# Expert FFN phase: turning the next block's rows ahead of the second matmul, with a double-buffered transposed input and a peeled last turn

A Trainium2 kernel in raw Bass, reviewed for correctness before it was run.

## The reference

~~~python
import numpy as np
import jax
import jax.numpy as jnp
def _softmax(x, axis=-1):
    return jax.nn.softmax(x, axis=axis)
def _gelu(x):
    return jax.nn.gelu(x, approximate=True)
def _silu(x):
    return jax.nn.silu(x)
def _sigmoid(x):
    return jax.nn.sigmoid(x)
def _layernorm(x, axis=-1, eps=1e-05):
    m = jnp.mean(x, axis=axis, keepdims=True)
    v = jnp.var(x, axis=axis, keepdims=True)
    return (x - m) / jnp.sqrt(v + eps)
def _scatter_add(tgt, idx, src, axis=0):
    return tgt.at[idx].add(src)
def _segment_sum(src, seg, n):
    return jax.ops.segment_sum(src, seg, n)
kernel_name = 'mk_gnn_ffn_d1_gnn_r8_f3f018'
def setup_inputs(seed: int=0):
    np.random.seed(seed)
    _w = jnp.asarray
    def _rec_inputs():
        import jax
        import jax.numpy as jnp
        _gk = jax.random.key(seed)
        x = -0.0003713 + 1 * jax.random.normal(jax.random.fold_in(_gk, 1), (12500, 256), jnp.float32)
        src = jax.random.randint(jax.random.fold_in(_gk, 2), (200000,), 0, 12500, jnp.int32)
        dst = jax.random.randint(jax.random.fold_in(_gk, 3), (200000,), 0, 12500, jnp.int32)
        _o = jnp.argsort(dst, stable=True)
        src = src[_o]
        dst = dst[_o]
        edge_attr_128 = -5.16925e-05 + 1.00005 * jax.random.normal(jax.random.fold_in(_gk, 11), (200000, 128), jnp.float32)
        return (x, src, dst, edge_attr_128)
    x, src, dst, edge_attr_128 = _rec_inputs()
    def _L0_gnn_setup():
        import jax, jax.numpy as jnp
        import numpy as np
        N_NODES = 6250
        N_EDGES = 100000
        IN_DIM = 256
        OUT_DIM = 256
        HEADS = 1
        EDGE_DIM = 128
        NEG_SLOPE = 0.01
        key = jax.random.key(seed)
        ks = jax.random.split(key, 8)
        x = jax.random.normal(ks[0], (N_NODES, IN_DIM), dtype=jnp.float32)
        edge_index = jax.random.randint(ks[1], (2, N_EDGES), 0, N_NODES, dtype=jnp.int64)
        edge_attr = jax.random.normal(ks[2], (N_EDGES, EDGE_DIM), dtype=jnp.float32)
        hc = HEADS * OUT_DIM
        Wn = jax.random.normal(ks[3], (hc, IN_DIM), dtype=jnp.float32) / np.sqrt(IN_DIM)
        bn = jnp.zeros((hc,), dtype=jnp.float32)
        We = jax.random.normal(ks[4], (hc, EDGE_DIM), dtype=jnp.float32) / np.sqrt(EDGE_DIM)
        be = jnp.zeros((hc,), dtype=jnp.float32)
        attn = jax.random.normal(ks[5], (1, HEADS, OUT_DIM), dtype=jnp.float32) * np.sqrt(2.0 / (HEADS * OUT_DIM + 1))
        return {'x': x, 'edge_index': edge_index, 'edge_attr': edge_attr, 'Wn': Wn, 'bn': bn, 'We': We, 'be': be, 'attn': attn}
    _L0_gnn_all = _L0_gnn_setup()
    _L0_gnn_in = {k: v for k, v in _L0_gnn_all.items() if k in ('Wn', 'bn', 'We', 'be', 'attn')}
    del _L0_gnn_all
    def _L0_ffn_setup():
        import math
        import jax, jax.numpy as jnp
        import numpy as np
        CAPACITY_FACTOR = 1.25
        key = jax.random.key(seed)
        ks = jax.random.split(key, 5)
        B, L, D, F, E = (8, 1024, 256, 1024, 8)
        h = jax.random.normal(ks[0], (B, L, D), dtype=jnp.float32)
        gate_w = jax.random.normal(ks[1], (D, E), dtype=jnp.float32) * 0.02
        gate_b = jnp.zeros((E,), dtype=jnp.float32)
        w1 = jax.random.normal(ks[2], (E, D, F), dtype=jnp.float32) * (1.0 / math.sqrt(D))
        b1 = jnp.zeros((E, F), dtype=jnp.float32)
        w2 = jax.random.normal(ks[3], (E, F, D), dtype=jnp.float32) * (1.0 / math.sqrt(F))
        b2 = jnp.zeros((E, D), dtype=jnp.float32)
        return {'h': h, 'gate_w': gate_w, 'gate_b': gate_b, 'w1': w1, 'b1': b1, 'w2': w2, 'b2': b2}
    _L0_ffn_all = _L0_ffn_setup()
    _L0_ffn_in = {k: v for k, v in _L0_ffn_all.items() if k in ('gate_w', 'gate_b', 'w1', 'b1', 'w2', 'b2')}
    del _L0_ffn_all
    return {'x': x, 'src': src, 'dst': dst, 'edge_attr_128': edge_attr_128, 'L0_gnn_Wn': _L0_gnn_in['Wn'], 'L0_gnn_bn': _L0_gnn_in['bn'], 'L0_gnn_We': _L0_gnn_in['We'], 'L0_gnn_be': _L0_gnn_in['be'], 'L0_gnn_attn': _L0_gnn_in['attn'], 'L0_ffn_gate_w': _L0_ffn_in['gate_w'], 'L0_ffn_gate_b': _L0_ffn_in['gate_b'], 'L0_ffn_w1': _L0_ffn_in['w1'], 'L0_ffn_b1': _L0_ffn_in['b1'], 'L0_ffn_w2': _L0_ffn_in['w2'], 'L0_ffn_b2': _L0_ffn_in['b2']}
def reference(x, src, dst, edge_attr_128, L0_gnn_Wn, L0_gnn_bn, L0_gnn_We, L0_gnn_be, L0_gnn_attn, L0_ffn_gate_w, L0_ffn_gate_b, L0_ffn_w1, L0_ffn_b1, L0_ffn_w2, L0_ffn_b2):
    import jax
    import jax.numpy as jnp
    def _L0_gnn_ref(x, edge_index, edge_attr, Wn, bn, We, be, attn):
        import jax, jax.numpy as jnp
        import numpy as np
        N_NODES = 6250
        N_EDGES = 100000
        IN_DIM = 256
        OUT_DIM = 256
        HEADS = 1
        EDGE_DIM = 128
        NEG_SLOPE = 0.01
        N = x.shape[0]
        H, C = (attn.shape[1], attn.shape[2])
        src, dst = (edge_index[0], edge_index[1])
        h = x @ Wn.T + bn
        e = edge_attr @ We.T + be
        xj = h[src].reshape(-1, H, C)
        ee = e.reshape(-1, H, C)
        a = jax.nn.leaky_relu(jnp.sum((xj + ee) * attn, axis=-1), NEG_SLOPE)
        m = jax.ops.segment_max(a, dst, num_segments=N)
        a = jnp.exp(a - m[dst])
        denom = jax.ops.segment_sum(a, dst, num_segments=N)
        a = a / (denom[dst] + 1e-16)
        msg = (xj * a[..., None]).reshape(-1, H * C)
        out = jax.ops.segment_sum(msg, dst, num_segments=N)
        return jax.nn.relu(out)
    def _L0_ffn_ref(h, gate_w, gate_b, w1, b1, w2, b2):
        import math
        import jax, jax.numpy as jnp
        import numpy as np
        CAPACITY_FACTOR = 1.25
        B, L, D = h.shape
        E = gate_w.shape[1]
        T = B * L
        C = max(1, math.ceil(CAPACITY_FACTOR * T / E))
        x = h.reshape(T, D)
        logits = x @ gate_w + gate_b
        probs = jax.nn.softmax(logits, axis=-1)
        idx = jnp.argmax(probs, axis=-1)
        prb = jnp.take_along_axis(probs, idx[:, None], axis=1)[:, 0]
        one_hot = jax.nn.one_hot(idx, E, dtype=jnp.float32)
        pos = (jnp.cumsum(one_hot, axis=0) * one_hot).sum(-1).astype(jnp.int32) - 1
        kept = pos < C
        pos_safe = jnp.where(kept, pos, C)
        buf = jnp.zeros((E, C, D), dtype=h.dtype).at[idx, pos_safe].set(x, mode='drop')
        hmid = jax.nn.relu(jnp.einsum('ecd,edf->ecf', buf, w1) + b1[:, None, :])
        ybuf = jnp.einsum('ecf,efd->ecd', hmid, w2) + b2[:, None, :]
        pos_g = jnp.minimum(pos, C - 1)
        y_tok = ybuf[idx, pos_g] * (prb * kept)[:, None]
        y = y_tok.reshape(B, L, D)
        y = jnp.nan_to_num(y, nan=0.0, posinf=10000.0, neginf=-10000.0)
        return y
    edge_index = jnp.stack([src, dst])
    x = x + _L0_gnn_ref(_layernorm(x, axis=-1), edge_index, edge_attr_128, L0_gnn_Wn, L0_gnn_bn, L0_gnn_We, L0_gnn_be, L0_gnn_attn)
    x = x + _L0_ffn_ref(_layernorm(x, axis=-1)[None], L0_ffn_gate_w, L0_ffn_gate_b, L0_ffn_w1, L0_ffn_b1, L0_ffn_w2, L0_ffn_b2)[0]
    return x
_drawn_inputs = setup_inputs
def setup_inputs(seed=0):
    import zlib
    import numpy as np
    out = dict(_drawn_inputs(seed))
    spreads = {'L0_gnn_bn': (0.0, 0.1),
     'L0_gnn_be': (0.0, 0.8),
     'L0_ffn_gate_b': (0.0, 0.1),
     'L0_ffn_b1': (0.0, 0.66),
     'L0_ffn_b2': (0.0, 0.465)}
    factors = {}
    for name, (base, spread) in spreads.items():
        noise = np.random.default_rng([zlib.crc32(name.encode()), seed]).standard_normal(out[name].shape)
        drawn = base * np.exp(spread * noise) if base else spread * noise
        out[name] = jnp.asarray(drawn.astype(out[name].dtype))
    for name, factor in factors.items():
        out[name] = (out[name] * factor).astype(out[name].dtype)
    return out
~~~

## The kernel before

This version passed the check below.

Parts that the change does not touch are left out, as marked.

~~~python
from contextlib import ExitStack
import concourse.bass as bass
from concourse import mybir
F32 = mybir.dt.float32
BF16 = mybir.dt.bfloat16
I32 = mybir.dt.int32
ALU = mybir.AluOpType
ACT = mybir.ActivationFunctionType
AX = mybir.AxisListType
ds = bass.ds
P = 128
BIG = 1e30
CHUNK_STEPS = 16
SLOPE = 0.01
EPS = 1e-5
F32_MAX = 3.4028234663852886e38
def ceil_div(a, b):
    return -(-a // b)
class Sizes:
    def __init__(self, x, src, edge_attr, w1):
        self.nodes, self.dim = x.shape
        self.edges = src.shape[1]
# ... lines 23 to 46 left out
def step_tables(nc, z, src, dst, T, D):
    B, K = z.step_blocks, z.table
    pad = z.pad_edges - z.edges
    pad_node = z.node_tiles * P - 1
    with ExitStack() as ctx:
        sb = lambda name, shape, dt=F32: ctx.enter_context(nc.sbuf_tensor(name, shape, dt))
# ... lines 53 to 71 left out
        ps = ctx.enter_context(nc.psum_tensor("table_ps", [P, 4, 512], F32))
# ... lines 73 to 84 left out
        def _(sp):
# ... lines 86 to 98 left out
            with nc.allow_non_contiguous_dma(reason="one element per tile or step"):
                sp.dma_start(ends_i[:, 0, :], D["dst"][0, :].rearrange("(b q i) -> q b i", q=P, i=P)[:, :, P - 1])\
                  .then_inc(ends_loaded, 16)
                sp.wait_ge(turns_ready, 1)
                sp.dma_start(by_q(D["turns"]), ends[:, 2, :]).then_inc(turns_saved, 16)
                sp.wait_ge(turns_saved, 16)
                sp.dma_start(turns_all[:], row(D["turns"]).to_broadcast([P, K])).then_inc(turns_loaded, 16)
                sp.wait_ge(tails_ready, 1)
                sp.dma_start(by_q(D["tails"], 1), ends[:, 0, :]).then_inc(tails_saved, 16)
                sp.wait_ge(tails_saved, 16)
                sp.dma_start(before[:], by_q(D["tails"])).then_inc(before_loaded, 16)
                sp.wait_ge(small_ready, 2)
                G = CHUNK_STEPS
# ... lines 112 to 212 left out
        def _(pe):
            pe.wait_ge(pos_ready, 1)
            for b in range(B):
                for n, table in enumerate((starts, rows)):
# ... lines 217 to 219 left out
                    one = table[:, b, :] if n == 0 else table[:, 1, b, :]
                    nc.tensor.transpose(ps[:, k % 4, 0:P], one, T["ident"][:]).then_inc(turned, 1)
def weights(nc, z, Wn, bn, We, be, attn, T):
    K = z.k1
    with ExitStack() as ctx:
        sb = lambda name, shape, dt=F32: ctx.enter_context(nc.sbuf_tensor(name, shape, dt))
# ... lines 226 to 232 left out
        ps = [ctx.enter_context(nc.psum_tensor(f"weight_ps{i}", [P, 512], F32)) for i in range(6)]
# ... lines 234 to 284 left out
def behind(z, n, u, ring):
    if u >= ring:
        return n * z.turn + u - ring + 1
    return (n - 1) * z.turn + max(w for w in range(z.turn) if w % ring == u) + 1
def node_turns(engine, z, turn):
    turn(0, True)
    with engine.Fori(1, z.turns) as n:
        turn(n, False)
def node_table(nc, z, x, T, D, acc):
    K, W, U = z.k1, z.row, z.turn
    RING, HR = 3, 5
    with ExitStack() as ctx:
        sem = z.semaphore
        many = lambda name, shape: [ctx.enter_context(nc.sbuf_tensor(f"{name}{u}", shape, F32)) for u in range(U)]
# ... lines 299 to 301 left out
        zeros = ctx.enter_context(nc.sbuf_tensor("zeros", [P, 8, z.dim], F32))
        psT = [ctx.enter_context(nc.psum_tensor(f"node_psT{i}", [P, K, P], F32)) for i in range(RING)]
        psH = [ctx.enter_context(nc.psum_tensor(f"node_psH{i}", [P, 512], F32)) for i in range(HR)]
# ... lines 305 to 311 left out
        def _(sp):
            def turn(n, first, last=False):
                for u in range(U):
                    if not first:
# ... lines 316 to 333 left out
        def _(act):
            def store(n, u, last=False):
                act.wait_ge(row_ready, n * U + u + 1)
                if last:
# ... lines 338 to 341 left out
            def turn(n, first):
# ... lines 343 to 347 left out
                for u in range(U):
                    act.wait_ge(xn_turned, n * U + u + 1)
                    if not first:
                        act.wait_ge(h_ready, (n - 1) * U + u + 1)
                    nc.scalar.copy(xnT[u][:], psT[u % RING][:]).then_inc(xnT_ready, 1)
                if not first:
                    for u in range(U):
# ... lines 355 to 358 left out
            for u in range(U):
                act.wait_ge(row_saved[u], 16 * z.turns)
        @block.vector
        def _(v):
            def rows(n, first=False):
                for u in range(U):
                    v.wait_ge(h_ready, n * U + u + 1)
                    if not first:
                        v.wait_ge(row_saved[u], 16 * n)
                    nc.vector.tensor_tensor(row[u][:], psH[u % HR][:, 0:W], T["bias"][:], ALU.add).then_inc(row_ready, 1)
            def turn(n, looped=False):
                first = not looped and n == 0
                for u in range(U):
# ... lines 372 to 395 left out
        def _(pe):
            def turn(n, first):
# ... lines 398 to 405 left out
                for u in range(U):
                    pe.wait_ge(xnT_ready, n * U + u + 1)
                    if not (first and u < HR):
                        pe.wait_ge(row_ready, behind(z, n, u, HR))
                    for k in range(K):
                        last = nc.tensor.matmul(psH[u % HR][:, 0:W], xnT[u][:, k, :], T["wn"][:, k, :],
                                                start=(k == 0), stop=(k == K - 1))
                    last.then_inc(h_ready, 1)
            node_turns(pe, z, turn)
def early(c, k):
    return isinstance(c, int) and c < k
def in_threes(engine, start, end, group):
    numbered = lambda a, b: [(c % 3, c // 3, c) for c in range(a, b)]
    a, b = min(end, 3 * ceil_div(start, 3)), max(start, 3 * (end // 3))
# ... lines 420 to 428 left out
def edges(nc, z, edge_attr, T, D, acc):
    C, G, W, DC = z.chunks, CHUNK_STEPS, z.row, z.dot_chunks
    S = z.dim + 1
    RING = 4
    H = G // 2
    LEAD = z.node_tiles
    with ExitStack() as ctx:
        sb = lambda name, shape, dt=F32: ctx.enter_context(nc.sbuf_tensor(name, shape, dt))
        ps = lambda name, shape: ctx.enter_context(nc.psum_tensor(name, shape, F32))
# ... lines 438 to 541 left out
        def _(v):
# ... lines 543 to 560 left out
            def score_steps(i, n, c, columns, ahead):
                first = early(c, 1)
                def align(g0, g1):
                    if g0 == 0:
                        v.wait_ge(dots_ready, c + 1 if c_has_dots else DC)
                        if not first:
                            v.wait_ge(raw_ready, c)
# ... lines 568 to 632 left out
                def end_columns():
                    v.wait_ge(cols_ready, c + 1)
                    if not first:
                        v.wait_ge(seg_b_ready, c)
                    nc.vector.tensor_copy(cols[:], psY[0:G, 0:2]).then_inc(cols_copied, 1)
                def first_segments():
                    v.wait_ge(cols_copied, c + 1)
# ... lines 640 to 687 left out
            def load(table):
                v.load(regs, table[0:1, :])
                return ([v.snap(r, min_val=0, max_val=(z.node_tiles - 1) * W) for r in regs[0:G]],
                        [v.snap(r, min_val=0, max_val=LEAD + z.table - 1) for r in regs[G:]])
            def group(chunks, with_dots=True, with_scores=True):
                for i, n, c in chunks:
                    up = lambda by: ((i + by) % 3, n + (i + by) // 3, c + by)
# ... lines 695 to 709 left out
            in_threes(v, DC - 1, C - 1, lambda chunks: group(chunks, with_dots=False))
            in_threes(v, C - 1, C, lambda chunks: group(chunks, with_scores=False))
        @block.scalar
        def _(act):
            def exps(c):
# ... lines 715 to 719 left out
                if not early(c, 1):
                    act.wait_ge(factor_ready, c)
                nc.scalar.activation(rescale[:], psY[:, 2:3], ACT.Exp).then_inc(rescale_ready, 1)
            def probs(i, c):
                act.wait_ge(exp_cols, c + 1)
# ... lines 725 to 728 left out
            def distance(c, g):
                if not (early(c, 1) and g < RING):
                    act.wait_ge(onehot_ready, c * G + g - RING + 1)
                nc.scalar.activation(dist[:, g % RING, :], T["iota"][:], ACT.Abs, bias=T["neg_pos"][:, ds(c * G + g, 1)])\
                         .then_inc(dist_ready, 1)
            def tile(i, c, g):
                act.wait_ge(dist_ready, c * G + g + 1)
                if g == 0:
                    act.wait_ge(prob_ready, c + 1)
                    act.wait_ge(neg_ready, c + 1)
                if not (early(c, 1) and g < RING):
                    act.wait_ge(step_summed, c * G + g - RING + 1)
                nc.scalar.activation(onehot[:, g % RING, :], dist[:, g % RING, :], ACT.Relu,
                                     scale=neg_prob[i][:, g:g + 1], bias=prob[i][:, g:g + 1]).then_inc(onehot_ready, 1)
            def group(chunks, last=False):
                for i, n, c in chunks:
                    for g in range(G):
# ... lines 746 to 757 left out
            in_threes(act, 3, C - 1, group)
            in_threes(act, C - 1, C, lambda chunks: group(chunks, last=True))
        @block.tensor
        def _(pe):
            def turn_scores(c):
                pe.wait_ge(score_ready, c + 1)
                if not early(c, 1):
                    pe.wait_ge(centred_ready, c)
                nc.tensor.transpose(psA[:, 0:P], score[:], T["ident"][:]).then_inc(score_rows, 1)
            def turn_ends(c):
                pe.wait_ge(seg_ready, c + 1)
                if not early(c, 1):
                    pe.wait_ge(ends_fwd_ready, c)
                pe.sem_inc(z.passed, 1)
                nc.tensor.transpose(psX[:, 0:2 * G:2], seg[:, 0:1], T["ident"][0:G, 0:G])
                nc.tensor.transpose(psX[:, 1:2 * G:2], seg[:, P - 1:P], T["ident"][0:G, 0:G]).then_inc(ends_rows, 1)
            def turn_back(c):
                pe.wait_ge(ends_ready, c + 1)
# ... lines 776 to 780 left out
                for n in range(2):
                    nc.tensor.transpose(psY[0:G, n:n + 1], ends[:, n:2 * G:2], T["ident"][0:1, 0:1])
                nc.tensor.matmul(psY[:, 2:3], T["ones"][0:1, 0:P], rise_on[:], start=True, stop=True)\
                         .then_inc(cols_ready, 1)
            def turn_exps(c):
# ... lines 786 to 789 left out
                pe.sem_inc(z.passed, 1)
                nc.tensor.transpose(psE[:, 0:G], expd[:], T["ident"][0:G, 0:G]).then_inc(exp_cols, 1)
            def tile(i, c, g):
                pe.wait_ge(onehot_ready, c * G + g + 1)
                if not (early(c, 1) and g < RING):
                    pe.wait_ge(step_added, c * G + g - RING + 1)
                nc.tensor.matmul(sums[g % RING][:, 0:S], onehot[:, g % RING, :], rows[i][:, g, 0:S],
                                 start=True, stop=True).then_inc(step_summed, 1)
            def group(chunks, last=False):
                for i, n, c in chunks:
                    for g in range(G):
                        tile(i, c, g)
                        if not last and g == 8:
                            turn_scores(c + 1)
                        if not last and g == 9:
                            turn_ends(c + 1)
                        if not last and g == 12:
                            turn_back(c + 1)
                    if not last:
# ... lines 809 to 814 left out
            in_threes(pe, 3, C - 1, group)
            in_threes(pe, C - 1, C, lambda chunks: group(chunks, last=True))
def gate(nc, z, x, gate_w, gate_b, T, acc):
    NT, E, K, U, W = z.node_tiles, z.experts, z.k1, z.turn, z.row
    RING = 3
    x1 = lambda t: acc[:, ds(t * W, z.dim)]
    with ExitStack() as ctx:
        sb = lambda name, shape, dt=F32: ctx.enter_context(nc.sbuf_tensor(name, shape, dt))
# ... lines 823 to 830 left out
        psT = [ctx.enter_context(nc.psum_tensor(f"gate_psT{i}", [P, K, P], F32)) for i in range(RING)]
        psL = ctx.enter_context(nc.psum_tensor("gate_psL", [P, U, E], F32))
        psR = ctx.enter_context(nc.psum_tensor("route_ps", [P, 4, 512], F32))
        w_loaded, inv_ready = sem("gate_w_loaded"), sem("inv_ready")
        x_loaded, before_x = z.rows_in, 16 * z.turns
        (gnn_ready, x1_ready, stats_ready, mv_ready, std_ready, rstd_ready, mean_ready, xn_ready, xn_turned,
         xnT_ready, l_ready, logit_ready) = map(sem, (
# ... lines 838 to 846 left out
        keep = sb("route_keep", [P, E, NT])
        before, after = sb("before", [P, E, NT]), sb("after", [P, E, NT])
        place, kept, slot_f = sb("place", [P, NT]), sb("kept", [P, NT]), sb("slot_f", [P, NT])
        block = ctx.enter_context(nc.Block())
        @block.sync
        def _(sp):
            sp.dma_start(gw[:], gate_w.rearrange("(k p) e -> p k e", p=P)).then_inc(w_loaded, 16)
            sp.dma_start(gb[:], gate_b.rearrange("(a b e) -> a b e", a=1, b=1).to_broadcast([P, U, E])).then_inc(w_loaded, 16)
            def turn(n, first, last=False):
                for u in range(U):
                    if not first:
                        sp.wait_ge(x1_ready, (n - 1) * U + u + 1)
                    load_rows(sp, z, xt[u][:], x, n * U + u, last and u == U - 1, x_loaded[u])
            turn(0, True)
            with sp.Fori(1, z.turns - 1) as n:
                turn(n, False)
            turn(z.turns - 1, False, True)
        @block.scalar
        def _(act):
            def relus(n, first):
                for u in range(U):
                    if not first:
                        act.wait_ge(x1_ready, (n - 1) * U + u + 1)
                    nc.scalar.activation(gnn[u][:], x1(n * U + u), ACT.Relu, scale=inv[:, ds(n * U + u, 1)])\
                             .then_inc(gnn_ready, 1)
            def turn(n, first, last=False):
                for u in range(U):
                    act.wait_ge(mv_ready, n * U + u + 1)
# ... lines 875 to 877 left out
                if not last:
                    relus(n + 1, False)
                for u in range(U):
                    act.wait_ge(xn_turned, n * U + u + 1)
                    if not first:
                        act.wait_ge(l_ready, (n - 1) * U + u + 1)
                    nc.scalar.copy(xnT[u][:], psT[u % RING][:]).then_inc(xnT_ready, 1)
            act.wait_ge(inv_ready, 1)
            relus(0, True)
            turn(0, True)
            with act.Fori(1, z.turns - 1) as n:
                turn(n, False)
            turn(z.turns - 1, False, True)
            act.wait_ge(shifted, 1)
            nc.scalar.activation(w_b[:], w_a[:], ACT.Exp).then_inc(exped, 1)
        @block.vector
        def _(v):
# ... lines 895 to 933 left out
            node_turns(v, z, turn)
            add_bias(z.turns - 1)
            v.wait_ge(logit_ready, z.turns)
            wide = lambda t: t[:].unsqueeze(2).to_broadcast([P, NT, E])
            link(nc.vector.tensor_scalar(tri[:], T["iota"][:, 0:P], T["part"][:, 0:1], None, ALU.is_ge))
# ... lines 939 to 954 left out
            for n in range(2):
                link(nc.vector.tensor_copy(before[:, n * h:(n + 1) * h, :],
                                           psR[:, 2 + n, 0:h * NT].rearrange("p (e t) -> p e t", e=h)))
            f = lambda t: t[:].rearrange("p e t -> p (e t)")
            link(nc.vector.tensor_tensor_scan(f(after), f(keep), f(before), 0.0, ALU.mult, ALU.add))
            link(nc.vector.tensor_tensor(after[:], after[:], before[:], ALU.subtract))
            for n in range(2):
                link(nc.vector.tensor_tensor(before[:, n * h:(n + 1) * h, :], after[:, n * h:(n + 1) * h, :],
                                             psR[:, n, 0:h * NT].rearrange("p (e t) -> p e t", e=h), ALU.add))
            link(nc.vector.tensor_tensor(after[:], before[:], hot[:], ALU.mult))
            link(nc.vector.tensor_reduce(place[:], after[:].rearrange("p e t -> p t e"), AX.X, ALU.add))
            link(nc.vector.tensor_scalar(kept[:], place[:], z.capacity + 0.5, None, ALU.is_lt))
# ... lines 967 to 971 left out
            nc.vector.tensor_copy(T["slot"][:], slot_f[:])
        @block.tensor
        def _(pe):
            def turn(n, first):
                for u in range(U):
                    pe.wait_ge(xn_ready, n * U + u + 1)
                    if not (first and u < RING):
                        pe.wait_ge(xnT_ready, behind(z, n, u, RING))
                    for k in range(K):
                        last = nc.tensor.transpose(psT[u % RING][:, k, :], xn[u][:, k * P:(k + 1) * P],
                                                   T["ident"][:])
                    last.then_inc(xn_turned, 1)
                if not first:
                    pe.wait_ge(logit_ready, n)
                for u in range(U):
                    pe.wait_ge(xnT_ready, n * U + u + 1)
                    for k in range(K):
                        last = nc.tensor.matmul(psL[:, u, :], xnT[u][:, k, :], gw[:, k, :], start=(k == 0), stop=(k == K - 1))
                    last.then_inc(l_ready, 1)
            pe.wait_ge(w_loaded, 32)
# ... lines 992 to 994 left out
            for n in range(2):
                half = hot[:, n * h:(n + 1) * h, :].rearrange("p e t -> p (e t)")
                nc.tensor.matmul(psR[:, n, 0:h * NT], tri[:], half, start=True, stop=True)
                last = nc.tensor.matmul(psR[:, 2 + n, 0:h * NT], T["ones"][:, 0:P], half, start=True, stop=True)
            last.then_inc(counted, 1)
def dispatch(nc, z, T, D, x1):
    NT, U = z.node_tiles, z.turn
    with ExitStack() as ctx:
        sb = lambda name, shape, dt=F32: ctx.enter_context(nc.sbuf_tensor(name, shape, dt))
        sem = z.semaphore
        out = [sb(f"sent_row{u}", [P, z.dim]) for u in range(U)]
        idx = [sb(f"sent_idx{u}", [P, 1], I32) for u in range(U)]
        row_ready, idx_ready = sem("sent_row_ready"), sem("sent_idx_ready")
        sent = z.rows_pool
        block = ctx.enter_context(nc.Block())
        @block.vector
        def _(v):
            def turn(n, first):
                for u in range(U):
                    if not first:
                        v.wait_ge(sent[u], 16 * n)
                    t = n * U + u
                    nc.vector.tensor_scalar(out[u][:], x1[:, ds(t * z.row, z.dim)], T["mean"][:, ds(t, 1)],
                                            T["rstd"][:, ds(t, 1)], ALU.subtract, ALU.mult).then_inc(row_ready, 1)
            node_turns(v, z, turn)
        @block.gpsimd
        def _(pool):
            def turn(n, first):
                for u in range(U):
                    if not first:
                        pool.wait_ge(sent[u], 16 * n)
                    nc.gpsimd.tensor_copy(idx[u][:], T["slot"][:, ds(n * U + u, 1)]).then_inc(idx_ready, 1)
                    pool.wait_ge(idx_ready, n * U + u + 1)
                    pool.wait_ge(row_ready, n * U + u + 1)
                    pool.sem_inc(z.passed, 1)
                    pool.indirect_dma_start(D["buf"][:, :], bass.IndirectOffsetOnAxis(idx[u][:, 0:1], 0), out[u][:], None,
                                            bounds_check=z.experts * z.slots - 1, oob_is_err=False).then_inc(sent[u], 16)
            node_turns(pool, z, turn)
            for u in range(U):
                pool.wait_ge(sent[u], 16 * z.turns)
def experts(nc, z, w1, b1, w2, b2, T, D):
    E, NB, K1, K2, TB = z.experts, z.blocks, z.k1, z.k2, z.block // P
    HR = 4
    turns = E // 2
    with ExitStack() as ctx:
        sb = lambda name, shape, dt=F32: ctx.enter_context(nc.sbuf_tensor(name, shape, dt))
        sem = z.semaphore
        pair = lambda name: [sem(f"{name}{i}") for i in range(2)]
        ps = lambda name, k: [ctx.enter_context(nc.psum_tensor(f"{name}{i}", [P, 512], F32)) for i in range(k)]
        w1s = [sb(f"w1s{i}", [P, K1, z.hidden]) for i in range(2)]
        w2s = [sb(f"w2s{i}", [P, K2, z.dim]) for i in range(2)]
        b1s = [sb(f"b1s{i}", [P, K2]) for i in range(2)]
        b2s = [sb(f"b2s{i}", [P, z.dim]) for i in range(2)]
        xs = [sb(f"slot_rows{i}", [P, TB, z.dim]) for i in range(2)]
        xT = sb("slot_xT", [P, K1, z.block])
        hT = sb("slot_hT", [P, K2, z.block])
        ys = [sb(f"slot_y{i}", [P, TB, z.dim]) for i in range(2)]
        psT, psH, psY = ps("exp_psT", 2), ps("exp_psH", HR), ps("exp_psY", 2)
        w_loaded, x_loaded, y_saved = pair("w_loaded"), pair("slots_loaded"), pair("y_saved")
        x_turned, xT_ready, h_ready, hT_ready, y_ready, y_copied = (
            sem("x_turned"), sem("xT_ready"), sem("h_summed"), sem("hT_ready"), sem("y_summed"), sem("y_copied"))
        block = ctx.enter_context(nc.Block())
        def number(m, i, b):
            return 2 * NB * m + i * NB + b
        def uses(m, i, b):
            return NB * m + (i * NB + b) // 2 + 1
        def all_blocks(engine, one, before=None):
            for i in range(2):
                if before:
                    before(0, i, True)
                for b in range(NB):
                    one(0, i, b, True)
            with engine.Fori(1, turns) as m:
                for i in range(2):
                    if before:
                        before(m, i, False)
                    for b in range(NB):
                        one(m, i, b, False)
        @block.sync
        def _(sp):
            w1_v = w1.rearrange("e (k p) f -> (e k) p f", p=P)
            w2_v = w2.rearrange("e (k p) n -> (e k) p n", p=P)
            b1_v = b1.rearrange("e (k p) -> (e k) p", p=P)
            def load_w(m, i, first):
                e = 2 * m + i
                if not first:
                    sp.wait_ge(y_copied, (2 * m + i - 1) * NB * TB)
                sp.dma_start(w1s[i][:], w1_v[ds(e * K1, K1)].rearrange("k p f -> p k f")).then_inc(w_loaded[i], 16)
                sp.dma_start(w2s[i][:], w2_v[ds(e * K2, K2)].rearrange("k p n -> p k n")).then_inc(w_loaded[i], 16)
                with nc.allow_non_contiguous_dma(reason="1024 biases, one per partition and column"):
                    sp.dma_start(b1s[i][:], b1_v[ds(e * K2, K2)].rearrange("k p -> p k")).then_inc(w_loaded[i], 16)
                sp.dma_start(b2s[i][:], b2[ds(e, 1), :].to_broadcast([P, z.dim])).then_inc(w_loaded[i], 16)
            def load_x(m, i, b, first):
                i2 = (i * NB + b) % 2
                if not (first and i * NB + b < 2):
                    sp.wait_ge(x_turned, (number(m, i, b) - 1) * K1)
                sp.dma_start(xs[i2][:], D["buf"][ds(number(m, i, b) * z.block, z.block), :]
                             .rearrange("(t p) n -> p t n", p=P)).then_inc(x_loaded[i2], 16)
            all_blocks(sp, load_x, load_w)
        @block.tensor
        def _(pe):
            def one(m, i, b, first):
                blk, i2, start = number(m, i, b), (i * NB + b) % 2, first and i * NB + b == 0
                pe.wait_ge(x_loaded[i2], 16 * uses(m, i, b))
                for k in range(K1):
                    if not start:
                        pe.wait_ge(xT_ready, (blk - 1) * K1 + k + 1)
                    for t in range(TB):
                        last = nc.tensor.transpose(psT[k % 2][:, t * P:(t + 1) * P], xs[i2][:, t, k * P:(k + 1) * P],
                                                   T["ident"][:])
                    last.then_inc(x_turned, 1)
                if b == 0:
                    pe.wait_ge(w_loaded[i], 64 * (m + 1))
                pe.wait_ge(xT_ready, (blk + 1) * K1)
                for f in range(K2):
                    if not (start and f < HR):
                        pe.wait_ge(hT_ready, blk * K2 + f - HR + 1)
                    for k in range(K1):
                        last = nc.tensor.matmul(psH[f % HR][:], w1s[i][:, k, f * P:(f + 1) * P], xT[:, k, :],
                                                start=(k == 0), stop=(k == K1 - 1))
                    last.then_inc(h_ready, 1)
                pe.wait_ge(hT_ready, (blk + 1) * K2)
                for t in range(TB):
                    if not (start and t < 2):
                        pe.wait_ge(y_copied, blk * TB + t - 1)
                    for k in range(K2):
                        last = nc.tensor.matmul(psY[t % 2][:, 0:z.dim], hT[:, k, t * P:(t + 1) * P], w2s[i][:, k, :],
                                                start=(k == 0), stop=(k == K2 - 1))
                    last.then_inc(y_ready, 1)
            all_blocks(pe, one)
        @block.scalar
        def _(act):
            def one(m, i, b, first):
                blk = number(m, i, b)
                for f in range(K2):
                    act.wait_ge(h_ready, blk * K2 + f + 1)
                    if f == 0 and not (first and i * NB + b == 0):
                        act.wait_ge(y_ready, blk * TB)
                    nc.scalar.activation(hT[:, f, :], psH[f % HR][:], ACT.Relu, bias=b1s[i][:, f:f + 1])\
                             .then_inc(hT_ready, 1)
            all_blocks(act, one)
        @block.vector
        def _(v):
            def one(m, i, b, first):
                blk, i2 = number(m, i, b), (i * NB + b) % 2
                for k in range(K1):
                    v.wait_ge(x_turned, blk * K1 + k + 1)
                    if k == 0 and not (first and i * NB + b == 0):
                        v.wait_ge(h_ready, blk * K2)
                    nc.vector.tensor_copy(xT[:, k, :], psT[k % 2][:]).then_inc(xT_ready, 1)
                if not (first and i * NB + b < 2):
                    v.wait_ge(y_saved[i2], 16 * (uses(m, i, b) - 1))
                for t in range(TB):
                    v.wait_ge(y_ready, blk * TB + t + 1)
                    nc.vector.tensor_tensor(ys[i2][:, t, :], psY[t % 2][:, 0:z.dim], b2s[i][:], ALU.add).then_inc(y_copied, 1)
            all_blocks(v, one)
        @block.gpsimd
        def _(pool):
            def one(m, i, b, first):
                blk, i2 = number(m, i, b), (i * NB + b) % 2
                pool.wait_ge(y_copied, (blk + 1) * TB)
                pool.dma_start(D["y"][ds(blk * z.block, z.block), :].rearrange("(t p) n -> p t n", p=P), ys[i2][:])\
                    .then_inc(y_saved[i2], 16)
            all_blocks(pool, one)
            for i2 in range(2):
                pool.wait_ge(y_saved[i2], 16 * NB * turns)
def combine(nc, z, T, D, x1, out):
    NT, U = z.node_tiles, z.turn
    with ExitStack() as ctx:
        many = lambda name, shape, dt=F32: [ctx.enter_context(nc.sbuf_tensor(f"{name}{u}", shape, dt)) for u in range(U)]
        sem = z.semaphore
        y, ty, low, side, res = (many(n, [P, z.dim]) for n in ("y", "ty", "y_low", "y_side", "res"))
        finite = many("finite", [P, z.dim], I32)
        idx = many("y_idx", [P, 1], I32)
        y_set, idx_ready, scaled, low_ready, side_ready, finite_ready, res_ready, picked, summed = map(
            sem, ("y_set", "y_idx_ready", "y_scaled", "y_low_ready", "y_side_ready", "y_finite_ready",
                  "res_ready", "y_picked", "res_summed"))
        got, saved = z.rows_pool, z.rows_out
        before = 16 * z.turns
        block = ctx.enter_context(nc.Block())
        @block.gpsimd
        def _(pool):
            def turn(n, first):
                for u in range(U):
                    if not first:
                        pool.wait_ge(scaled, (n - 1) * U + u + 1)
                    else:
                        nc.gpsimd.memset(y[u][:], 0.0).then_inc(y_set, 1)
                        pool.wait_ge(y_set, u + 1)
                    nc.gpsimd.tensor_copy(idx[u][:], T["slot"][:, ds(n * U + u, 1)]).then_inc(idx_ready, 1)
                    pool.wait_ge(idx_ready, n * U + u + 1)
                    pool.sem_inc(z.passed, 1)
                    pool.indirect_dma_start(y[u][:], None, D["y"][:, :], bass.IndirectOffsetOnAxis(idx[u][:, 0:1], 0),
                                            bounds_check=z.experts * z.slots - 1, oob_is_err=False).then_inc(got[u], 16)
            node_turns(pool, z, turn)
        @block.scalar
        def _(act):
            def turn(n, first):
                for u in range(U):
                    act.wait_ge(got[u], before + 16 * n + 16)
                    if not first:
                        act.wait_ge(picked, (n - 1) * U + u + 1)
                    nc.scalar.activation(ty[u][:], y[u][:], ACT.Copy, scale=T["weight"][:, ds(n * U + u, 1)])\
                             .then_inc(scaled, 1)
# ... lines 1199 to 1205 left out
        def _(v):
            def turn(n, first):
                for u in range(U):
                    v.wait_ge(scaled, n * U + u + 1)
                    if not first:
                        v.wait_ge(saved[u], before + 16 * n)
                    nc.vector.tensor_scalar(low[u][:], ty[u][:], -F32_MAX, None, ALU.is_lt).then_inc(low_ready, 1)
                    nc.vector.tensor_scalar(finite[u][:], ty[u][:], 0.0, 0.0, ALU.mult, ALU.is_equal)\
# ... lines 1214 to 1231 left out
        def _(sp):
            def save(n, u, last=False):
                sp.wait_ge(summed, n * U + u + 1)
                if last:
                    sp.dma_start(out[(NT - 1) * P:z.nodes, :], low[u][0:z.last_rows, :]).then_inc(saved[u], 16)
                else:
                    sp.dma_start(out[ds((n * U + u) * P, P), :], low[u][:]).then_inc(saved[u], 16)
            with sp.Fori(0, z.turns - 1) as n:
                for u in range(U):
                    save(n, u)
            for u in range(U):
                save(z.turns - 1, u, last=(u == U - 1))
            for u in range(U):
                sp.wait_ge(saved[u], before + 16 * z.turns)
def gnn_moe(nc, x, src, dst, edge_attr, Wn, bn, We, be, attn, gate_w, gate_b, w1, b1, w2, b2, out):
    z = Sizes(x, src, edge_attr, w1)
    with ExitStack() as ctx:
        z.semaphore = lambda name: ctx.enter_context(nc.semaphore(name))
        z.passed = z.semaphore("passed")
        z.rows_in = [z.semaphore(f"rows_in{u}") for u in range(z.turn)]
        z.rows_pool = [z.semaphore(f"rows_pool{u}") for u in range(z.turn)]
        z.rows_out = [z.semaphore(f"rows_out{u}") for u in range(z.turn)]
        sb = lambda name, shape, dt=F32: ctx.enter_context(nc.sbuf_tensor(name, shape, dt))
        dram = lambda name, shape, dt=F32: nc.dram_tensor(name, shape, dt, kind="Internal").ap()
        D = {
            "src": dram("src_padded", [1, z.pad_edges], I32),
            "dst": dram("dst_padded", [1, z.pad_edges], I32),
            "src_cols": dram("src_columns", [P, z.table], I32),
            "turns": dram("tile_turns", [z.table]),
            "tails": dram("step_tails", [z.table + 1]),
            "masks": dram("segment_masks", [z.table, 3 * P]),
# ... lines 1263 to 1269 left out
        T = {
            "iota_i": sb("iota_i", [P, P], I32), "part_i": sb("part_i", [P, 1], I32),
            "iota": sb("iota", [P, P]), "part": sb("part", [P, 1]),
            "ones": sb("ones", [P, P]), "ident": sb("ident", [P, P]), "eps": sb("eps", [P, 1]),
            "mean": sb("mean", [P, z.node_tiles]), "rstd": sb("rstd", [P, z.node_tiles]),
            "weight": sb("expert_weight", [P, z.node_tiles]), "slot": sb("slot", [P, z.node_tiles], I32),
        }
        acc = sb("node_sums", [P, z.node_tiles * z.row])
        with ExitStack() as gnn:
            sb = lambda name, shape, dt=F32: gnn.enter_context(nc.sbuf_tensor(name, shape, dt))
# ... lines 1280 to 1285 left out
            with nc.sbuf_tensor("wn_t", [P, z.k1, z.row], F32) as wn_t, \
                    nc.sbuf_tensor("bias_row", [P, z.row], F32) as bias_row:
# ... lines 1288 to 1295 left out
INPUTS = ["x", "src", "dst", "edge_attr_128", "L0_gnn_Wn", "L0_gnn_bn", "L0_gnn_We", "L0_gnn_be", "L0_gnn_attn",
          "L0_ffn_gate_w", "L0_ffn_gate_b", "L0_ffn_w1", "L0_ffn_b1", "L0_ffn_w2", "L0_ffn_b2"]
def kernel(**inputs):
    import numpy as np
    import concourse.bacc as bacc
    from concourse.bass_utils import run_bass_kernel_spmd
    nc = bacc.Bacc("TRN2", target_bir_lowering=False, num_devices=1)
    arrays, args = {}, []
    for name in INPUTS:
# ... lines 1305 to 1308 left out
        args.append(nc.dram_tensor(f"in_{name}", a.shape, mybir.dt.from_np(a.dtype), kind="ExternalInput").ap())
    shape = inputs["x"].shape
    args.append(nc.dram_tensor("out", shape, F32, kind="ExternalOutput").ap())
    gnn_moe(nc, *args)
    r = run_bass_kernel_spmd(nc, [arrays], core_ids=[0])
    return r.results[0]["out"]
~~~

## The change

The change software-pipelines the expert phase. While ScalarE finishes the ReLU of one block's hidden activations, TensorE transposes the next block's rows and VectorE copies them out of PSUM, so the next first-layer matmuls find their input ready. `xT` becomes a pair of buffers picked by block parity. Block 0 is turned before the loop, and the last turn is peeled so that the final block has no successor to prepare.

~~~diff
--- before.py
+++ after.py
@@ -1045,9 +1045,9 @@
         w2s = [sb(f"w2s{i}", [P, K2, z.dim]) for i in range(2)]
         b1s = [sb(f"b1s{i}", [P, K2]) for i in range(2)]
         b2s = [sb(f"b2s{i}", [P, z.dim]) for i in range(2)]
         xs = [sb(f"slot_rows{i}", [P, TB, z.dim]) for i in range(2)]
-        xT = sb("slot_xT", [P, K1, z.block])
+        xT = [sb(f"slot_xT{i}", [P, K1, z.block]) for i in range(2)]
         hT = sb("slot_hT", [P, K2, z.block])
         ys = [sb(f"slot_y{i}", [P, TB, z.dim]) for i in range(2)]
         psT, psH, psY = ps("exp_psT", 2), ps("exp_psH", HR), ps("exp_psY", 2)
         w_loaded, x_loaded, y_saved = pair("w_loaded"), pair("slots_loaded"), pair("y_saved")
@@ -1057,20 +1057,21 @@
         def number(m, i, b):
             return 2 * NB * m + i * NB + b
         def uses(m, i, b):
             return NB * m + (i * NB + b) // 2 + 1
+        def following(m, i, b):
+            return (m, i, b + 1) if b + 1 < NB else (m, 1, 0) if i == 0 else (m + 1, 0, 0)
         def all_blocks(engine, one, before=None):
-            for i in range(2):
-                if before:
-                    before(0, i, True)
-                for b in range(NB):
-                    one(0, i, b, True)
-            with engine.Fori(1, turns) as m:
+            def turn(m, first=False, last=False):
                 for i in range(2):
                     if before:
-                        before(m, i, False)
+                        before(m, i, first)
                     for b in range(NB):
-                        one(m, i, b, False)
+                        one(m, i, b, first, last and i == 1 and b == NB - 1)
+            turn(0, first=True)
+            with engine.Fori(1, turns - 1) as m:
+                turn(m)
+            turn(turns - 1, last=True)
         @block.sync
         def _(sp):
             w1_v = w1.rearrange("e (k p) f -> (e k) p f", p=P)
             w2_v = w2.rearrange("e (k p) n -> (e k) p n", p=P)
@@ -1083,49 +1084,54 @@
                 sp.dma_start(w2s[i][:], w2_v[ds(e * K2, K2)].rearrange("k p n -> p k n")).then_inc(w_loaded[i], 16)
                 with nc.allow_non_contiguous_dma(reason="1024 biases, one per partition and column"):
                     sp.dma_start(b1s[i][:], b1_v[ds(e * K2, K2)].rearrange("k p -> p k")).then_inc(w_loaded[i], 16)
                 sp.dma_start(b2s[i][:], b2[ds(e, 1), :].to_broadcast([P, z.dim])).then_inc(w_loaded[i], 16)
-            def load_x(m, i, b, first):
+            def load_x(m, i, b, first, last):
                 i2 = (i * NB + b) % 2
                 if not (first and i * NB + b < 2):
                     sp.wait_ge(x_turned, (number(m, i, b) - 1) * K1)
                 sp.dma_start(xs[i2][:], D["buf"][ds(number(m, i, b) * z.block, z.block), :]
                              .rearrange("(t p) n -> p t n", p=P)).then_inc(x_loaded[i2], 16)
             all_blocks(sp, load_x, load_w)
         @block.tensor
         def _(pe):
-            def one(m, i, b, first):
-                blk, i2, start = number(m, i, b), (i * NB + b) % 2, first and i * NB + b == 0
+            def turn_rows(m, i, b, first):
+                blk, i2 = number(m, i, b), (i * NB + b) % 2
                 pe.wait_ge(x_loaded[i2], 16 * uses(m, i, b))
                 for k in range(K1):
-                    if not start:
+                    if not first:
                         pe.wait_ge(xT_ready, (blk - 1) * K1 + k + 1)
                     for t in range(TB):
-                        last = nc.tensor.transpose(psT[k % 2][:, t * P:(t + 1) * P], xs[i2][:, t, k * P:(k + 1) * P],
-                                                   T["ident"][:])
-                    last.then_inc(x_turned, 1)
+                        op = nc.tensor.transpose(psT[k % 2][:, t * P:(t + 1) * P], xs[i2][:, t, k * P:(k + 1) * P],
+                                                 T["ident"][:])
+                    op.then_inc(x_turned, 1)
+            def one(m, i, b, first, last):
+                blk, i2, start = number(m, i, b), (i * NB + b) % 2, first and i * NB + b == 0
                 if b == 0:
                     pe.wait_ge(w_loaded[i], 64 * (m + 1))
                 pe.wait_ge(xT_ready, (blk + 1) * K1)
                 for f in range(K2):
                     if not (start and f < HR):
                         pe.wait_ge(hT_ready, blk * K2 + f - HR + 1)
                     for k in range(K1):
-                        last = nc.tensor.matmul(psH[f % HR][:], w1s[i][:, k, f * P:(f + 1) * P], xT[:, k, :],
-                                                start=(k == 0), stop=(k == K1 - 1))
-                    last.then_inc(h_ready, 1)
+                        op = nc.tensor.matmul(psH[f % HR][:], w1s[i][:, k, f * P:(f + 1) * P], xT[i2][:, k, :],
+                                              start=(k == 0), stop=(k == K1 - 1))
+                    op.then_inc(h_ready, 1)
+                if not last:
+                    turn_rows(*following(m, i, b), False)
                 pe.wait_ge(hT_ready, (blk + 1) * K2)
                 for t in range(TB):
                     if not (start and t < 2):
                         pe.wait_ge(y_copied, blk * TB + t - 1)
                     for k in range(K2):
-                        last = nc.tensor.matmul(psY[t % 2][:, 0:z.dim], hT[:, k, t * P:(t + 1) * P], w2s[i][:, k, :],
-                                                start=(k == 0), stop=(k == K2 - 1))
-                    last.then_inc(y_ready, 1)
+                        op = nc.tensor.matmul(psY[t % 2][:, 0:z.dim], hT[:, k, t * P:(t + 1) * P], w2s[i][:, k, :],
+                                              start=(k == 0), stop=(k == K2 - 1))
+                    op.then_inc(y_ready, 1)
+            turn_rows(0, 0, 0, True)
             all_blocks(pe, one)
         @block.scalar
         def _(act):
-            def one(m, i, b, first):
+            def one(m, i, b, first, last):
                 blk = number(m, i, b)
                 for f in range(K2):
                     act.wait_ge(h_ready, blk * K2 + f + 1)
                     if f == 0 and not (first and i * NB + b == 0):
@@ -1134,24 +1140,29 @@
                              .then_inc(hT_ready, 1)
             all_blocks(act, one)
         @block.vector
         def _(v):
-            def one(m, i, b, first):
+            def copy_turned(m, i, b, two_before):
                 blk, i2 = number(m, i, b), (i * NB + b) % 2
                 for k in range(K1):
                     v.wait_ge(x_turned, blk * K1 + k + 1)
-                    if k == 0 and not (first and i * NB + b == 0):
-                        v.wait_ge(h_ready, blk * K2)
-                    nc.vector.tensor_copy(xT[:, k, :], psT[k % 2][:]).then_inc(xT_ready, 1)
+                    if k == 0 and two_before:
+                        v.wait_ge(h_ready, (blk - 1) * K2)
+                    nc.vector.tensor_copy(xT[i2][:, k, :], psT[k % 2][:]).then_inc(xT_ready, 1)
+            def one(m, i, b, first, last):
+                blk, i2 = number(m, i, b), (i * NB + b) % 2
+                if not last:
+                    copy_turned(*following(m, i, b), not (first and i * NB + b == 0))
                 if not (first and i * NB + b < 2):
                     v.wait_ge(y_saved[i2], 16 * (uses(m, i, b) - 1))
                 for t in range(TB):
                     v.wait_ge(y_ready, blk * TB + t + 1)
                     nc.vector.tensor_tensor(ys[i2][:, t, :], psY[t % 2][:, 0:z.dim], b2s[i][:], ALU.add).then_inc(y_copied, 1)
+            copy_turned(0, 0, 0, False)
             all_blocks(v, one)
         @block.gpsimd
         def _(pool):
-            def one(m, i, b, first):
+            def one(m, i, b, first, last):
                 blk, i2 = number(m, i, b), (i * NB + b) % 2
                 pool.wait_ge(y_copied, (blk + 1) * TB)
                 pool.dma_start(D["y"][ds(blk * z.block, z.block), :].rearrange("(t p) n -> p t n", p=P), ys[i2][:])\
                     .then_inc(y_saved[i2], 16)
~~~

## The check

The check is the build for the chip, then a run in the instruction-level simulator with its race detector on. The run must end, and the outputs must be finite and agree with the reference within bounds. The ways it can end:

A. it passes
B. a data race: two accesses to the same memory (SBUF, PSUM or DRAM) that nothing orders, a PSUM bank conflict among them
C. a semaphore race: a wait that different increments can meet, or an increment or clear that is not ordered with a wait and can change what the wait sees
D. deadlock or hang: instructions wait on each other for ever, whether the build finds the cycle, the simulator stops, or the run times out
E. NaN or inf turns up in an output or on the way
F. wrong values: finite, but they differ from the reference by more than the check allows
G. a read of memory that was never written or still holds another tile's data, or an access out of bounds
H. the build refuses the kernel: no space, an operand or instruction that the hardware rules do not allow, or a check of the builder such as low-precision accumulation
I. the chip stops the program with an error

## The review, before the run

Sizes used: dim 256 and hidden 1024 give K1 = 2 and K2 = 8. The full-bank `psH` output implies a block of 512, so TB = 4. Capacity is 1954, so NB = 4. With E = 8, turns = 4 and there are 32 blocks, with blk = 8m + 4i + b.

**Trip coverage.** `turn(0)`, `Fori(1, 3)` and `turn(3, last=True)` cover m = 0..3. `following` takes (m,0,3) to (m,1,0) and (m,1,3) to (m+1,0,0), so blk always rises by one. From m = 2 it reaches block 24, where the peeled turn begins. PE and VectorE each do block 0 up front and one successor in each of blocks 0..30. Both therefore handle 32 blocks, matching the 32 loads on SP. `x_turned` and `xT_ready` both end at 64.

**xT, the place deserving least trust.** VectorE writes block B into `xT[B % 2]`, which was last read by the first-layer matmuls of B-2. The guard is `v.wait_ge(h_ready, (blk - 1) * K2)` with blk = B, which means blocks 0..B-2 have finished. For B = 2 it waits for 8, the end of block 0. For B = 0 and 1 the guard is skipped, and nothing has read either buffer yet. The argument `not (first and i * NB + b == 0)` is false only when the successor is block 1. Parity holds across turns: 7 % 2 = 1, then 0.

**xT, read after write.** `pe.wait_ge(xT_ready, (blk + 1) * K1)` still stands before the first-layer matmuls. They read `xT[i2]` with the current block's parity.

**psT.** PE rewrites `psT[k % 2]` for blk+1 after `xT_ready` reaches blk*2+k+1, which is VectorE's copy of the same bank for blk. Only block 0 skips this wait.

**xs.** SP reloads `xs[i2]` after `x_turned >= (blk-1)*K1`, so blk-2 has been transposed. PE waits for 16 * uses, and `uses` equals blk//2 + 1 here. Each parity has its own semaphore and one load in flight.

**Deadlock.**
- PE order is H(n), T(n+1), Y(n). VectorE order is copy(n+1), add(n).
- copy(n+1) needs T(n+1) and H(n-1), both issued before Y(n).
- Y(n) at t >= 2 needs add(n), which follows a copy that can already proceed.
- ScalarE's first activation of block n needs Y(n-1), which precedes H(n) on PE.
- T(4e) runs inside block 4e-1 and needs a load queued behind `load_w` of expert e. That waits for `y_copied >= (e-1)*16`, which ends at block 4e-5. VectorE passes it without needing T(4e). No cycle exists.

**Weights.** `load_w` overwrites a pair only after all adds of expert e-2. Transposing early reads no weights, and the `w_loaded` wait still precedes the first-layer matmuls. ScalarE and VectorE reach the biases through `h_ready` and `y_ready`.

**hT, psH, psY, ys.** Their waits are unchanged and their counts agree. `psY` at t = 0 waits for blk*4-1, the add of the previous t = 2. `y_saved` waits for the previous use of the same parity.

**PSUM space.** 2 + 4 + 2 banks, each a separate 2 KiB tensor. PE and the readers work on the same bank only after a semaphore. The Trainium skill's PSUM page makes bank and quadrant the unit to guard, and these waits do so.

**SBUF space.** The new buffer adds 4096 bytes per partition, bringing this phase to about 75.8 KB. With `node_sums` at roughly 98 tiles x 258 x 4 = 101 KB and about 4 KB of constants, the total is near 181 KB. The skill's SBUF page puts usable space at about 208 KiB. The exact row width is in omitted lines, but it has margin.

**Python and registers.** `op` replaces the local `last`, so the new flag is not shadowed. All callbacks take five arguments, and `load_w` still takes three. Expressions with `m + 1` are affine, like the `n + 1` already used in `gate`.

**Numerics and initialisation.** The same products run in the same order. Each `xT` half is fully written before it is read.

Chances: A 92%, B 2%, C 1%, D 2%, E 0.3%, F 0.7%, G 0.5%, H 1.3%, I 0.2%.

Forecast: A

## The result

The version passed the check.

## Why

The version passes because each reordered access still has a wait before it, and the new orders on TensorE and VectorE match. The sizes are inferred from the reference and visible shapes: K1 = 2, K2 = 8, TB = 4, NB = 4, turns = 4, 32 blocks.

**Order of the queues.** TensorE now runs, for block n: first layer, transposes of n+1, second layer. VectorE runs: copy of n+1, then the adds of n. The copy of n+1 needs the transposes of n+1 and the first layer of n-1, which stand ahead of the second layer of n, so it does not wait for an add of n. If `turn_rows(*following(m, i, b), False)` stood after the second layer, block 0 would hang. TensorE at t = 2 waits on `pe.wait_ge(y_copied, blk * TB + t - 1)`, that is, for 1. VectorE stands before that add, in the copy of block 1, waiting for `x_turned` to reach 3, and the transposes that raise it lie behind TensorE's own wait (not run).

**The end of the sequence.** Block 31 has no successor. The peeled `turn(turns - 1, last=True)` makes `last` true only there, on both engines. Without it TensorE would wait for 16 * 17 = 272 on `x_loaded[0]`, while the sixteen loads of that parity give 256. That would be a hang (not run).

**The name `last`.** It is now a parameter, and instruction handles are called `op`. Had the matmul result kept the name `last`, the later `if not last:` would have tested the handle. An ordinary Python object is true, so the transposes would be skipped while VectorE waited for them (not run).

**xT.** The halves alternate by `(i * NB + b) % 2`. This equals the parity of the block number for any NB, since 2 * NB is even. The copy of block B waits with `v.wait_ge(h_ready, (blk - 1) * K2)`, so the first layer of B-2, the last reader of that half, is over. Blocks 0 and 1 skip it and fill halves nobody has read. Before reading, TensorE keeps `pe.wait_ge(xT_ready, (blk + 1) * K1)`. Using the current block's parity for the successor's copy would have fed the first layer the wrong rows or an unwritten half (not run).

There is a second order here. The copy also waits for `x_turned` of its own block, and those transposes follow the first layer of the previous block on TensorE. The Trainium skill's TensorE page says matmuls start and end in program order. By that rule the `h_ready` wait has already been met when `x_turned` arrives.

**psT.** The transposes of n+1 wait for `xT_ready` at n * K1 + k + 1. TensorE already waited for (n + 1) * K1 before the first layer of n, so both banks are empty by then.

**Loads.** Block 4e is turned inside block 4e-1, and its load sits behind `load_w` of expert e. That waits for `y_copied` at (e - 1) * 16, reached at block 4e-5. For e = 2 this is block 3, whose adds need nothing later than the copy of block 4. The wait is met well before block 7.

**Not settled.** The lines of `Sizes` are left out, so the sizes are inferred. The run does not show whether the race detector would accept the copies without the `h_ready` wait, nor whether the second half of `xT` is needed. It shows nothing about speed.

## On a chip

The pass leaves open how much time the overlap saves on a chip, and no chip run is shown. The reuse of PSUM and `xT` should not hinge on timing, because the code puts a semaphore wait before each reuse of the `psT`, `psH` and `psY` banks and of both `xT` halves; this rests on the code alone.

## The review in hindsight

The forecast was right. The step that decided it was writing down both queue orders, "PE order is H(n), T(n+1), Y(n). VectorE order is copy(n+1), add(n)", and checking that the waits between them point backwards, including the load behind `load_w`.

It also counted 32 blocks on both engines and saw that `op` keeps the flag from being shadowed.

One omission did no harm. The review gave `xT` the least trust and rested its reuse on the `h_ready` wait alone, which it read correctly. The copy's wait on `x_turned` already comes after the first layer of the previous block in TensorE's order. The psT wait is likewise met earlier, by the `xT_ready` wait before the first layer. A slip in the position of `turn_rows` against the second layer would have hung block 0 (not run); the review covered that position as one item of the deadlock list.

## What to carry to other kernels

When a stage is moved one block ahead, write the new order of each engine's queue side by side and check that every wait is met by something issued earlier, across the loop's edges too. Count the prologue, the loop and the peeled end against the loads, so that the last block asks for no successor. Check the reuse of each buffer against the block that last used it (two back for a pair picked by block parity, one back for a buffer used in every block), and look for names that a new flag shares with an old local variable.
